# A change to a kernel

A Trainium2 kernel in Tile for eight cores. Each change is traced through the code before it is run; then its result is given, and at the end why.

## The inputs

From the reference program:

~~~python
kernel_name = 'mk_conv_attn_hybrid_d2_conv_nchw256_r4_ddac19'
~~~

The reference program's inputs, by name, type and shape, before any split over the cores:

~~~text
x: bfloat16 [4, 64, 56, 56]
L0_conv_w1c: bfloat16 [32, 64]
L0_conv_b1c: bfloat16 [32]
L0_conv_w2c: bfloat16 [32, 64]
L0_conv_b2c: bfloat16 [32]
L0_conv_w3c: bfloat16 [64, 64]
L0_conv_b3c: bfloat16 [64]
L0_conv_bn1_g: bfloat16 [32]
L0_conv_bn1_b: bfloat16 [32]
L0_conv_bn1_m: bfloat16 [32]
L0_conv_bn1_v: bfloat16 [32]
L0_conv_cw1: bfloat16 [32, 32]
L0_conv_bn2_g: bfloat16 [32]
L0_conv_bn2_b: bfloat16 [32]
L0_conv_bn2_m: bfloat16 [32]
L0_conv_bn2_v: bfloat16 [32]
L0_conv_cw2: bfloat16 [8, 32]
L0_conv_cw2_b: bfloat16 [8]
L1_attn_att_w: bfloat16 [192]
L1_attn_z_w: bfloat16 [64, 128]
L1_attn_z_b: bfloat16 [64]
L1_attn_r_w: bfloat16 [64, 128]
L1_attn_r_b: bfloat16 [64]
L1_attn_f_w: bfloat16 [64, 128]
L1_attn_f_b: bfloat16 [64]
L1_ffn_Wg: bfloat16 [64, 8]
L1_ffn_bg: bfloat16 [8]
L1_ffn_W1: bfloat16 [8, 64, 256]
L1_ffn_b1: bfloat16 [8, 256]
L1_ffn_W2: bfloat16 [8, 256, 64]
L1_ffn_b2: bfloat16 [8, 64]
~~~

## The kernel

This version passes the check below. Parts that the changes do not touch are left out, as marked.

~~~python
import contextlib
import numpy as np
import concourse.bass as bass
from concourse import mybir
AF = mybir.ActivationFunctionType
ALU = mybir.AluOpType
AX = mybir.AxisListType
BF = mybir.dt.bfloat16
HF = mybir.dt.float16
F32 = mybir.dt.float32
NODE = 128
SAFE_LIMIT = 75.0 ** 2 / 128
def input_shard_spec():
    return {"x": (("core_a", "core_b"), None, None, None)}
def _tables():
# ... lines 16 to 21 left out
    same = (g[:, None] == g[None, :]).astype(float) / 64
# ... lines 23 to 49 left out
    off = {n: i * 128 for i, n in enumerate(names)}
# ... lines 51 to 54 left out
def win(t, off, dims):
    a = t[:]
    return bass.AP(tensor=a.tensor, offset=a.offset + off, ap=[list(a.ap[0])] + [list(d) for d in dims])
def dram(t, off, dims):
    a = t[:]
    return bass.AP(tensor=a.tensor, offset=a.offset + off, ap=[list(d) for d in dims])
def _pair_sends(tc, cc, sem, src, dst):
    from concourse.libnrt import PhysicalAddress, get_dma_mask_from_physical, logical_to_physical_core_id
    from concourse.kernels.custom_comms.operand import DstId, remote_transfer
    inc = None
    for arm in tc.SwitchCoreId([mybir.EngineType.Pool], n=NODE):
        lg = arm.logical
        rank = lg % 8
        ps = logical_to_physical_core_id(lg, arm.node_id_4, trn_type="TRN2")
        pd = logical_to_physical_core_id(lg - rank + (rank ^ 1), arm.node_id_4, trn_type="TRN2")
        pa = PhysicalAddress.from_phys(pd)
        mask = get_dma_mask_from_physical(ps, pd)
        n = bin(mask).count("1")
        assert inc in (None, n)
        inc = n
# ... lines 75 to 86 stand in the diff
        V.tensor_copy(idb[:], C("ident"))
        one2 = SL.tile([2, 128], BF, name="one2")
        V.memset(one2[:], 1.0)
# ... lines 90 to 122 stand in the diff
                A.activation(pe[0:n, :], sc[0:n, 0:392], AF.Exp)
                mm(pa[:, 0:392], vsl[0:n, c, :], pe[0:n, :], start=c == 0, stop=c == 24)
            rd = SL.tile([64, 392], F32, name="rd_s")
            V.reciprocal(rd[:], pa[64:128, 0:392])
            V.tensor_tensor(slow[64 * h:64 * h + 64, 392 * b:392 * b + 392], pa[0:64, 0:392], rd[:], op=ALU.mult)
def kernel(tc, ins, outs):
    nc = tc.nc
    V, A, T, G, S = nc.vector, nc.scalar, nc.tensor, nc.gpsimd, nc.sync
    act = A.activation
    mm = T.matmul
    tt = V.tensor_tensor
    arr, off, mk = _tables()
# ... lines 135 to 138 left out
    st = contextlib.ExitStack()
    with st:
        P = st.enter_context(tc.sbuf_pool(name="sb", bufs=1))
        xs = P.tile([128, 34, 56], BF, name="xs")
        xi = x[0]
        ct = P.tile([128, arr.shape[1]], HF, name="ct")
# ... lines 145 to 149 left out
        S.dma_start(out=xs[0:64, 3:17, :], in_=xi[:, 0:14, :])
        A.dma_start(out=xs[64:128, 0:17, :], in_=xi[:, 25:42, :])
        G.dma_start(out=ct[:, 0:512], in_=tab[:, 0:512])
        S.dma_start(out=xs[0:64, 17:34, :], in_=xi[:, 14:31, :])
        A.dma_start(out=xs[64:128, 17:31, :], in_=xi[:, 42:56, :])
        for i, n in enumerate(("w1c", "w2c")):
            G.dma_start(out=wn[32 * i:32 * i + 32, :], in_=ins["L0_conv_" + n][:, :])
        G.dma_start(out=wn[64:128, :], in_=ins["L0_conv_w3c"][:, :])
        A.preload_act_table_set("natural_log_exp_and_others")
        S.dma_start(out=mkt[:], in_=tmk[bass.ds(pid, 1), :].rearrange("o p -> p o"))
        pn = ["bn1_g", "bn1_v", "bn2_g", "bn2_v", "bn1_b", "bn1_m", "bn2_b", "bn2_m", "b1c", "b2c"]
        for i, n in enumerate(pn):
            (G, S)[i % 2].dma_start(out=prow[i:i + 1, :], in_=dram(ins["L0_conv_" + n], 0, [[32, 1], [1, 32]]))
        S.dma_start(out=xs[0:64, 0:3, :], in_=xi[:, 3:0:-1, :])
        A.dma_start(out=xs[64:128, 31:34, :], in_=xi[:, 54:51:-1, :])
        A.dma_start(out=c1[:], in_=dram(ins["L0_conv_cw1"], 0, [[0, 4], [32, 32], [1, 32]]))
        G.dma_start(out=c2[:], in_=dram(ins["L0_conv_cw2"], 0, [[32, 8], [0, 4], [1, 32]]))
        S.dma_start(out=ct[:, 512:], in_=tab[:, 512:])
        def C(n, rows=slice(0, 128), w=128, o=0):
            return ct[rows, off[n] + o:off[n] + o + w]
        eps = P.tile([128, 1], F32, name="eps")
        V.memset(eps[:], 1e-5)
        t1 = P.tile([128, 2, 392], HF, name="t1")
        xta = P.tile([128, 2, 1568], HF, name="xta")
        pr2 = P.tile([128, 8], F32, name="pr2")
        conv = contextlib.ExitStack()
        CP = conv.enter_context(tc.sbuf_pool(name="conv", bufs=1))
# ... lines 177 to 191 left out
        S.dma_start(out=b3row[:], in_=dram(ins["L0_conv_b3c"], 0, [[64, 1], [1, 64]]))
        with tc.psum_pool(name="pp", bufs=1, reuse_waits="tile") as PP:
# ... lines 194 to 214 left out
            pg = PP.tile([128, 2], F32, name="pg")
# ... lines 216 to 251 left out
            pv = PP.tile([128, 2, 512], F32, name="pv")
# ... lines 253 to 305 left out
        S.dma_start(out=arow[:], in_=dram(ins["L1_attn_att_w"], 64, [[64, 1], [1, 128]]))
        wg = P.tile([64, 3, 2, 128], BF, name="wg")
        for i, n in enumerate(("z", "r", "f")):
            S.dma_start(out=wg[:, i, 1, :], in_=ins["L1_attn_%s_w" % n][:, :])
        w1s = P.tile([128, 8, 256], BF, name="w1s")
        w1v = ins["L1_ffn_W1"][:, :, :].rearrange("e d h -> d e h")
        S.dma_start(out=w1s[0:64, :, :], in_=w1v)
        S.dma_start(out=w1s[64:128, :, :], in_=w1v)
        w2s = P.tile([128, 8, 2, 64], BF, name="w2s")
        for cc_ in range(2):
            S.dma_start(out=w2s[:, :, cc_, :], in_=ins["L1_ffn_W2"][:, 128 * cc_:128 * cc_ + 128, :].rearrange("e h d -> h e d"))
        b1n = P.tile([16, 128], BF, name="b1n")
        S.dma_start(out=b1n[:], in_=ins["L1_ffn_b1"][:, :].rearrange("e (c h) -> (e c) h", c=2))
        b2s = P.tile([8, 64], BF, name="b2s")
        S.dma_start(out=b2s[:], in_=ins["L1_ffn_b2"][:, :])
        wgt = P.tile([128, 8], BF, name="wgt")
        for h in range(2):
            S.dma_start(out=wgt[64 * h:64 * h + 64, :], in_=ins["L1_ffn_Wg"][:, :])
        bgb = P.tile([98, 8], BF, name="bgb")
        S.dma_start(out=bgb[:], in_=dram(ins["L1_ffn_bg"], 0, [[0, 98], [1, 8]]))
        a2 = P.tile([1, 2, 64], F32, name="a2")
        ab_ = P.tile([1, 4], F32, name="ab_")
        unsafe_i = P.tile([1, 1], mybir.dt.int32, name="unsafe_i")
        slow = P.tile([128, 784], HF, name="slow")
        srow = P.tile([1, 128], F32, name="srow")
        sfe = P.tile([128, 1], F32, name="sfe")
        prs = P.tile([128, 2], F32, name="prs")
# ... lines 333 to 336 left out
        uv = u[:].rearrange("p (a b) -> p a b", b=56)
        x3f = x3p[:].rearrange("p s a b -> p (s a) b")
        G.tensor_copy(x3f[:, :, 0:3], x3f[:, :, 6:3:-1])
        G.tensor_copy(x3f[:, :, 59:62], x3f[:, :, 57:54:-1])
        x4f = x4[:].rearrange("p s a b -> p s (a b)")
        x3e = x3p[:].rearrange("p s a b -> p s (a b)")
        for kk in range(4):
            for g in range(4):
# ... lines 345 to 350 stand in the diff
        G.tensor_copy(identf[:], C("ident"))
        identb = CP.tile([128, 128], BF, name="identb")
        G.tensor_copy(identb[:], C("ident"))
        mxb = [CP.tile([128, 392], BF, name="mxb%d" % i) for i in range(2)]
        mx = [CP.tile([128, 392], F32, name="mx%d" % i) for i in range(2)]
        mxT = [CP.tile([98, 4, 32], F32, name="mxT%d" % i) for i in range(2)]
        for i in range(2):
            G.memset(mxb[i][64:128, :], 0.0)
# ... lines 359 to 365 stand in the diff
                    k = dy * 7 + slot[min(4 * j + kk, 6)]
                    mm(pl[32 * kk:32 * kk + 32, 0:392], w2bd[:], y2[:, k, :], start=True, stop=stop, skip_group_check=True)
            def sub(eng, o, n, src, dy):
                eng.tensor_tensor(o[:].rearrange("p k (a b) -> p k a b", b=56), uv.unsqueeze(1).to_broadcast([128, n, 7, 56]),
                                  win(src, dy * 62, [[2, n], [62, 7], [1, 56]]), op=ALU.subtract)
# ... lines 371 to 377 stand in the diff
                for i in range(4):
                    M[dy * 7 + i] = de[:, i, :]
            def diffs2(dy):
                do = dt_[dy]
                V.tensor_scalar(do[:], do[:], 0.0, None, op0=ALU.max)
                for i in range(4, 7):
                    M[dy * 7 + i] = do[:, i - 4, :]
            late = []
            def rowmax(blk, q):
                pl = P1.tile([128, 512], F32, name="plm")
                logits(pl, q, True)
                late.append((blk, q, pl))
            def rowmax2():
                for blk, q, pl in late:
# ... lines 392 to 394 left out
                    else:
                        tt(m[:], pl[:, 0:392], m[:], op=ALU.max)
                late.clear()
            def soft(dy):
                blk = int(dy >= NB)
                E = Es[dy] = WP.tile([128, 2, 392], HF, name="E", bufs=7)
                for j in range(2):
                    pl = PQ.tile([128, 512], F32, name="pl", bufs=2)
                    logits(pl, 2 * dy + j, False)
# ... lines 404 to 410 stand in the diff
                    (A if blk and g == 3 else S).dma_start(out=w[:, g].rearrange("p a b -> p (a b)"), in_=src)
            def prod(q):
                dy, j = quads[q]
                n = 128 - 32 * j
                pool = q in pool_q
                eng = G if pool else V
                pd = Pd[q] = WP.tile([128, 2, 1568], HF, name="pdg" if pool else "pd", bufs=2 if pool else 3)
                for s in range(2):
                    xin = win(x4, s * 34 * 62 + dy * 62 + 4 * j, [[62 * 7, 4], [62, 7], [1, 56]])[0:n]
                    win_ = Ws[dy][0:n, :, j, :].rearrange("p g (a b) -> p g a b", b=56)
                    eng.tensor_tensor(pd[0:n, s, :].rearrange("p (g a b) -> p g a b", g=4, b=56), win_, xin, op=ALU.mult)
            def accum(pacc, q, start, stop):
                n = 128 - 32 * quads[q][1]
                for s in range(2):
                    for g in range(4):
                        mm(pacc[32 * g:32 * g + 32, s, 0:392], C("selA", slice(0, n), 32), Pd[q][0:n, s, 392 * g:392 * g + 392],
                           start=start, stop=stop, skip_group_check=True)
            def summed(pS, dy, start, stop):
                for j in range(2):
                    n = 128 - 32 * j
                    for g in range(4):
                        mm(pS[32 * g:32 * g + 32, 0:392], C("selS", slice(0, n), 32, 32 * g), Es[dy][0:n, j, :],
                           start=start and j == 0, stop=stop and j == 1, skip_group_check=True)
            def guard():
                br2 = P.tile([5, 2, 64], BF, name="br2")
                G.tensor_copy(br2[:], brow[:].unsqueeze(1).to_broadcast([5, 2, 64]))
                pgd = PQ.tile([128, 512], F32, name="pgd", tag="pl", bufs=2)
                mm(pgd[:, 0:5], br2[:].rearrange("p a b -> p (a b)"), C("ident", slice(0, 5), 5), start=True, stop=True, skip_group_check=True)
                mm(pgd[:, 6:7], srow[:], onef[:], start=True, stop=True, skip_group_check=True)
                V.tensor_copy(pr2[:, 0:5], pgd[:, 0:5])
# ... lines 441 to 446 stand in the diff
                G.tensor_scalar(ab_[:, 1:2], ab_[:, 1:2], 64.0, None, op0=ALU.mult)
                G.tensor_tensor(ab_[:, 2:3], ab_[:, 0:1], ab_[:, 1:2], op=ALU.add)
                G.tensor_scalar(ab_[:, 3:4], ab_[:, 2:3], SAFE_LIMIT, None, op0=ALU.is_gt)
                G.tensor_copy(unsafe_i[:], ab_[:, 3:4])
                G.tensor_scalar(ab_[:, 3:4], ab_[:, 3:4], -1.0, 1.0, op0=ALU.mult, op1=ALU.add)
                G.tensor_copy(srow[:], ab_[:, 3:4].to_broadcast([1, 128]))
            def residual(P1):
# ... lines 454 to 479 left out
            ET = mybir.EngineType
            with tc.psum_pool(name="p1", bufs=2) as P1, tc.manual_schedule(engines={ET.PE, ET.Activation, ET.DVE}):
# ... lines 482 to 491 left out
                for k in range(0, 49, 2):
                    n = min(2, 49 - k)
                    py = P1.tile([128, 2, 512], F32, name="py")
# ... lines 495 to 507 left out
                        f()
                        m += 1
                    if ahead2 < 7 and k + 2 >= 7 * ahead2:
                        diffs2(ahead2)
                        ahead2 += 1
                    if ahead < 7 and k + 10 >= 7 * ahead:
                        diffs(ahead)
# ... lines 515 to 520 stand in the diff
                        f()
                rowmax2()
            with tc.psum_pool(name="p2", bufs=1) as P2, tc.manual_schedule(engines={ET.PE, ET.Activation, ET.DVE}):
                paccA = P2.tile([128, 2, 512], F32, name="paccA")
                prod(1)
                prod(0)
                mxh = urgent(combine1, 1)
# ... lines 528 to 535 left out
                prod(4)
                accum(paccA, 3, False, False)
                soft(6)
                prod(6)
                accum(paccA, 4, False, False)
                accum(paccA, 1, False, False)
                prod(7)
# ... lines 543 to 562 stand in the diff
                rS = WP.tile([128, 392], F32, name="rS", bufs=1)
# ... lines 564 to 573 stand in the diff
                    mm(paccB[:, s, 0:392], C("ident"), aA[:, s, :], start=False, stop=False, skip_group_check=True)
                prod(12)
# ... lines 576 to 655 stand in the diff
                nf = min(c1_, 24) - c0
# ... lines 657 to 675 stand in the diff
                n = 128 if gr[0] < 24 else 64
                if gr[0] == 0:
                    pac[qb] = PB.tile([128, 2, 512], F32, name="pacc2", tag="acc")
                pacc = pac[qb]
                for j, c in enumerate(gr):
                    for o in range(0, n, 64):
                        for m in range(2):
                            mm(pacc[64 * m:64 * m + 64, o // 64, 0:392], vt[o:o + 64, c, 64 * h + 64 * m:64 * h + 64 * m + 64], pe[o:o + 64, j, :],
                               start=c == 0, stop=c == 24 - o // 64, skip_group_check=True)
                if gr[0] == 24:
                    nu = slice(64 * h, 64 * h + 64)
                    de = slice(64 - 64 * h, 128 - 64 * h)
                    av = PX.tile([128, 392], F32, name="av", bufs=2)
                    V.tensor_copy(av[:], pacc[:, 0, 0:392])
                    tt(av[:], pacc[:, 1, 0:392], av[:], op=ALU.add)
# ... lines 691 to 806 stand in the diff
~~~

## The check

Each version is built for the chip and then run in the instruction-level simulator with its race detector on. The run must end, and the outputs must be finite and agree with the reference within bounds. A version can fail by a data race, a semaphore race, a deadlock, NaN or inf, wrong values, a read of memory that it has not written, or a refusal by the build. The simulator fills memory that was never written with NaN and refuses most reads of bytes that still belong to an earlier tile. Tile gives a tile its slot at its first write; tiles of one tag take their slots in the order in which the code first writes them, while other ready work may be reordered; a deadlock over slots is found when the kernel is built.

## Change 1, to the kernel above

~~~diff
--- before.py
+++ after.py
@@ -75,12 +75,12 @@
         cc.remote_dma_fused([remote_transfer(
             dst_ids=[DstId(rid=pa.rid, pnc=pa.pnc)], dma_engine_mask=mask, remote_sem=sem.sem, src=src, dst=dst)])
     return inc
-def _slow_attention(tc, xall, xta, pr2, C, slow):
+def _slow_attention(tc, PA, xall, xta, pr2, C, slow):
     nc = tc.nc
     V, A, T, G = nc.vector, nc.scalar, nc.tensor, nc.gpsimd
     mm = T.matmul
     chunks = [(128 * c, 128 if c < 24 else 64) for c in range(25)]
-    with tc.sbuf_pool(name="slw", bufs=1) as SL, tc.psum_pool(name="slp", bufs=1) as PL:
+    with tc.sbuf_pool(name="slw", bufs=1) as SL:
         qs = SL.tile([64, 1568], HF, name="qs")
         V.tensor_scalar(qs[:], xta[0:64, 0, :], pr2[0:64, 1:2], pr2[0:64, 0:1], op0=ALU.mult, op1=ALU.add)
         idb = SL.tile([128, 128], BF, name="idb")
@@ -90,33 +90,33 @@
         vsl = SL.tile([128, 25, 128], HF, name="vsl")
         V.memset(vsl[:, :, 64:128], 1.0)
         for c, (o, n) in enumerate(chunks):
-            pv = PL.tile([128, 64], HF, name="pv_s")
+            pv = PA.tile([128, 64], HF, name="pv_s", tag="sc")
             T.transpose(pv[0:n, :], xall[0:64, o:o + n], C("ident", slice(0, 64), 64))
             V.tensor_copy(vsl[0:n, c, 0:64], pv[0:n, :])
         for qb in range(4):
             h, b = divmod(qb, 2)
-            mm4 = SL.tile([98, 4, 2], F32, name="mm4")
+            mm4 = SL.tile([98, 4, 4], F32, name="mm4")
             nm = SL.tile([98, 4, 2], BF, name="nm")
             for t in range(4):
                 q0 = 392 * qb + 98 * t
-                for k in range(2):
-                    ps = PL.tile([98, 4, 512], F32, name="ps_s")
-                    for j in range(4):
-                        mm(ps[:, j, 0:392], qs[:, q0:q0 + 98], xall[0:64, 1568 * k + 392 * j:1568 * k + 392 * j + 392], start=True, stop=True)
-                    V.tensor_reduce(mm4[:, t, k:k + 1], ps[:, :, 0:392], axis=AX.XY, op=ALU.max)
+                for k in range(4):
+                    ps = PA.tile([98, 3, 512], F32, name="ps_s", tag="sc")
+                    for j in range(2):
+                        mm(ps[:, j, 0:392], qs[:, q0:q0 + 98], xall[0:64, 784 * k + 392 * j:784 * k + 392 * j + 392], start=True, stop=True)
+                    V.tensor_reduce(mm4[:, t, k:k + 1], ps[:, 0:2, 0:392], axis=AX.XY, op=ALU.max)
             m1 = SL.tile([98, 4, 1], F32, name="m1")
-            V.tensor_tensor(m1[:], mm4[:, :, 0:1], mm4[:, :, 1:2], op=ALU.max)
+            V.tensor_reduce(m1[:], mm4[:], axis=AX.X, op=ALU.max)
             V.tensor_scalar(m1[:], m1[:], -1.0, None, op0=ALU.mult)
             V.tensor_copy(nm[:, :, 0:1], m1[:])
             V.tensor_tensor(nm[:, :, 1:2], m1[:], nm[:, :, 0:1], op=ALU.subtract)
-            pn = PL.tile([2, 392], BF, name="pn_s")
+            pn = PA.tile([2, 392], BF, name="pn_s", tag="sc")
             for t in range(4):
                 T.transpose(pn[:, 98 * t:98 * t + 98], nm[:, t, :], idb[0:98, 0:98])
             nr = SL.tile([2, 392], BF, name="nr")
             V.tensor_copy(nr[:], pn[:])
-            pa = PL.tile([128, 512], F32, name="pa_s")
+            pa = PA.tile([128, 512], F32, name="pa_s", tag="sc")
+            sc = PA.tile([128, 512], F32, name="sc_s", tag="sc")
             for c, (o, n) in enumerate(chunks):
-                sc = PL.tile([128, 512], F32, name="sc_s")
                 mm(sc[0:n, 0:392], xall[0:64, o:o + n], qs[:, 392 * qb:392 * qb + 392], start=True, stop=False)
                 mm(sc[0:n, 0:392], one2[:, 0:n], nr[:], start=False, stop=True)
                 pe = SL.tile([128, 392], BF, name="pe_s")
@@ -345,6 +345,13 @@
                 n = 62 * (13 if g == 3 else 7)
                 o = kk if g == 0 else 0
                 S.dma_start(out=x4f[32 * kk:32 * kk + 32, :, 434 * g - kk + o:434 * g - kk + n], in_=x3e[32 * g:32 * g + 32, :, o:n])
+        wgT = P.tile([128, 3, 2, 64], BF, name="wgT")
+        b1T = P.tile([128, 16], F32, name="b1T")
+        vt = P.tile([128, 25, 192], HF, name="vt")
+        G.memset(vt[:, :, 64:128], 1.0)
+        for i in range(3):
+            G.tensor_copy(wg[:, i, 0, 0:64], wg[:, i, 1, 64:128])
+            G.tensor_copy(wg[:, i, 0, 64:128], wg[:, i, 1, 0:64])
         quads = [(dy, j) for dy in range(7) for j in range(2)]
         NB = 4
         identf = CP.tile([128, 128], F32, name="identf")
@@ -359,7 +366,7 @@
         slot = [0, 4, 1, 5, 2, 6, 3]
         with tc.sbuf_pool(name="wp", bufs=2) as WP, tc.psum_pool(name="pq", bufs=1) as PQ:
             M, Es, Ws, Pd = {}, {}, {}, {}
-            pool_q = (1, 5, 9)
+            pool_q = (1, 5, 9, 11)
             def logits(pl, q, stop):
                 dy, j = quads[q]
                 for kk in range(4):
@@ -371,7 +378,7 @@
             dt_ = {}
             def diffs(dy):
                 de = WP.tile([128, 4, 392], HF, name="de", bufs=3)
-                do = dt_[dy] = WP.tile([128, 3, 392], HF, name="do", bufs=3)
+                do = dt_[dy] = WP.tile([128, 3, 392], HF, name="do", bufs=2)
                 sub(V, de, 4, vp, dy)
                 V.tensor_scalar(de[:], de[:], 0.0, None, op0=ALU.max)
                 sub(G if dy in (1, 2, 3, 4, 5) else V, do, 3, vs, dy)
@@ -404,7 +411,7 @@
                     for kk in range(4):
                         mm(pl[32 * kk:32 * kk + 32, 0:392], C("negbc", w=32, o=32 * kk), mxb[blk][:], start=False, stop=True, skip_group_check=True)
                     act(E[:, j, :], pl[:, 0:392], AF.Exp)
-                w = Ws[dy] = WP.tile([128, 4, 2, 392], HF, name="w", bufs=6)
+                w = Ws[dy] = WP.tile([128, 4, 2, 392], HF, name="w", bufs=5)
                 st_ = E[:].ap[0][0]
                 for g in range(4):
                     src = bass.AP(tensor=E[:].tensor, offset=E[g:g + 1].offset, ap=[[4 * st_, 32], [0, 4], [1, 784]])
@@ -441,6 +448,15 @@
                 V.tensor_copy(sfe[:], pgd[:, 6:7])
                 G.tensor_scalar(pr2[:, 5:7], pr2[:, 3:5], 0.5, None, op0=ALU.mult)
                 G.tensor_scalar(prs[:], pr2[:, 0:2], sfe[:], None, op0=ALU.mult)
+            def wprep():
+                pgt = PQ.tile([128, 3, 2, 64], BF, name="pgt", tag="pl", bufs=2)
+                for i in range(3):
+                    for j in range(2):
+                        T.transpose(pgt[:, i, j, :], wg[:, i, j, :], identb[0:64, 0:64])
+                V.tensor_copy(wgT[:], pgt[:])
+                pb1 = PQ.tile([128, 16], BF, name="pb1", tag="pl", bufs=2)
+                T.transpose(pb1[:], b1n[:], identb[0:16, 0:16])
+                V.tensor_copy(b1T[:], pb1[:])
             def guard0():
                 V.tensor_reduce(ab_[:, 0:1], a2[:, 0, :], axis=AX.X, op=ALU.add)
                 V.tensor_reduce(ab_[:, 1:2], a2[:, 1, :], axis=AX.X, op=ALU.max)
@@ -515,6 +531,8 @@
                         ahead += 1
                     if k == 20:
                         guard()
+                    if k == 24:
+                        wprep()
                 for _, f in bg:
                     rowmax2()
                     if f:
@@ -543,20 +561,22 @@
                 accum(paccA, 6, False, False)
                 accum(paccA, 7, False, False)
                 prod(9)
+                prod(11)
                 pSA = P2.tile([128, 512], F32, name="pSA")
                 pSB = P2.tile([128, 512], F32, name="pSB")
                 paccB = P2.tile([128, 2, 512], F32, name="paccB")
-                for dy in range(NB):
-                    summed(pSA, dy, dy == 0, dy == NB - 1)
-                for dy in range(NB, 7):
-                    summed(pSB, dy, dy == NB, False)
                 pal = PQ.tile([128, 512], F32, name="pal", tag="pl", bufs=2)
                 mm(pal[:, 0:392], C("selS", slice(0, 64)), mxb[0][0:64, :], start=True, stop=False)
                 mm(pal[:, 0:392], C("nselS", slice(0, 64)), mxb[1][0:64, :], start=False, stop=True)
                 al = WP.tile([128, 392], HF, name="al", bufs=1)
                 act(al[:], pal[:, 0:392], AF.Exp)
+                for dy in range(NB):
+                    summed(pSA, dy, dy == 0, dy == NB - 1)
                 prod(8)
+                for dy in range(NB, 7):
+                    summed(pSB, dy, dy == NB, False)
                 accum(paccB, 8, True, False)
+                prod(10)
                 sA = WP.tile([128, 392], HF, name="sA", bufs=1)
                 tt(sA[:], pSA[:, 0:392], al[:], op=ALU.mult)
                 mm(pSB[:, 0:392], C("ident"), sA[:], start=False, stop=True, skip_group_check=True)
@@ -564,10 +584,7 @@
                 act(rS[:], pSB[:, 0:392], AF.Ln)
                 act(rS[:], rS[:], AF.Exp, scale=-1.0)
                 accum(paccA, 5, False, True)
-                prod(10)
                 accum(paccB, 10, False, False)
-                prod(11)
-                accum(paccB, 11, False, False)
                 aA = WP.tile([128, 2, 392], HF, name="aA", bufs=1)
                 tt(aA[:], paccA[:, :, 0:392], al[:].unsqueeze(1).to_broadcast([128, 2, 392]), op=ALU.mult)
                 for s in range(2):
@@ -576,80 +593,76 @@
                 accum(paccB, 12, False, False)
                 accum(paccB, 9, False, False)
                 prod(13)
+                accum(paccB, 11, False, False)
                 accum(paccB, 13, False, True)
                 tn = WP.tile([128, 2, 392], HF, name="tn", bufs=1)
                 tt(tn[:], paccB[:, :, 0:392], rS[:].unsqueeze(1).to_broadcast([128, 2, 392]), op=ALU.mult)
                 tt(t1[:], tn[:], xres[:], op=ALU.add)
         conv.close()
         AT = st.enter_context(tc.sbuf_pool(name="att", bufs=1))
-        t1b = AT.tile([128, 784], HF, name="t1b")
-        with tc.psum_pool(name="p3", bufs=1) as P3:
-            pc_ = P3.tile([128, 2, 512], F32, name="pc_")
-            for so in range(2):
-                for si in range(2):
-                    mm(pc_[:, so, 0:392], C("Csame" if so == si else "Cdiff"), t1[:, si, :], start=si == 0, stop=si == 1)
-            sq = AT.tile([128, 2, 392], BF, name="sq")
-            act(sq[:], pc_[:, :, 0:392], AF.Square)
-            pvar = P3.tile([128, 512], F32, name="pvar")
-            for s in range(2):
-                mm(pvar[:, 0:392], C("J32"), sq[:, s, :], start=s == 0, stop=s == 1)
-            rs = AT.tile([128, 392], F32, name="rs")
-            act(rs[:], pvar[:, 0:392], AF.Ln, bias=eps[:])
-            act(rs[:], rs[:], AF.Exp, scale=-0.5)
-            xn = AT.tile([128, 2, 392], HF, name="xn")
-            tt(xn[:], pc_[:, :, 0:392], rs[:].unsqueeze(1).to_broadcast([128, 2, 392]), op=ALU.mult)
-            prl = P3.tile([128, 4, 512], F32, name="prl")
-            for s in range(2):
-                for g in range(4):
-                    mm(prl[:, g, 0:392], C("R%d" % s, slice(32 * g, 32 * g + 32)), xn[32 * g:32 * g + 32, s, :],
-                       start=s == 0, stop=s == 1, skip_group_check=True)
-            xo = xta[:, 0, :].rearrange("p (g n) -> p g n", g=4)
-            act(xo[:, 0:2, :], prl[:, 0:2, 0:392], AF.Copy)
-            V.tensor_copy(xo[:, 2:4, :], prl[:, 2:4, 0:392])
+        ET = mybir.EngineType
+        sq = AT.tile([128, 2, 2, 196], BF, name="sq")
+        rs = AT.tile([128, 2, 196], F32, name="rs")
+        xn = AT.tile([128, 2, 2, 196], HF, name="xn")
+        t1b = [AT.tile([128, 392], HF, name="t1b%d" % b) for b in range(2)]
+        with tc.psum_pool(name="p3", bufs=2, reuse_waits="tile") as P3:
+            for f in range(2):
+                fs = slice(196 * f, 196 * f + 196)
+                pc_ = P3.tile([128, 2, 256], F32, name="pc_")
+                for so in range(2):
+                    for si in range(2):
+                        mm(pc_[:, so, 0:196], C("Csame" if so == si else "Cdiff"), t1[:, si, fs], start=si == 0, stop=si == 1)
+                act(sq[:, f], pc_[:, :, 0:196], AF.Square)
+                pvar = P3.tile([128, 512], F32, name="pvar")
+                for s in range(2):
+                    mm(pvar[:, 0:196], C("J32"), sq[:, f, s, :], start=s == 0, stop=s == 1)
+                act(rs[:, f, :], pvar[:, 0:196], AF.Ln, bias=eps[:])
+                act(rs[:, f, :], rs[:, f, :], AF.Exp, scale=-0.5)
+                tt(xn[:, f], pc_[:, :, 0:196], rs[:, f, :].unsqueeze(1).to_broadcast([128, 2, 196]), op=ALU.mult)
+                xo = xta[:, 0, :].rearrange("p (g n) -> p g n", g=4)
+                for k in range(2):
+                    prl = P3.tile([128, 2, 256], F32, name="prl%d" % k)
+                    for s in range(2):
+                        for g in (2 * k, 2 * k + 1):
+                            mm(prl[:, g % 2, 0:196], C("R%d" % s, slice(32 * g, 32 * g + 32)), xn[32 * g:32 * g + 32, f, s, :],
+                               start=s == 0, stop=s == 1, skip_group_check=True)
+                    if k:
+                        V.tensor_copy(xo[:, 2 * k:2 * k + 2, fs], prl[:, :, 0:196])
+                    else:
+                        act(xo[:, 2 * k:2 * k + 2, fs], prl[:, :, 0:196], AF.Copy)
+        A.preload_act_table_set("exp_and_others")
         with tc.collective(replica_groups=[list(range(8))], shared_outs=[xta[:, 1, :]], sems=1, stream="pair") as cc:
             inc = _pair_sends(tc, cc, cc.sems[0], xta[:, 0, :], xta[:, 1, :])
             cc.wait_inc(cc.sems[0], inc, acquire=[xta[:, 1, :]])
         qt = AT.tile([128, 1568], HF, name="qt")
-        V.tensor_scalar(qt[:], xta[:, 0, :], prs[:, 1:2], prs[:, 0:1], op0=ALU.mult, op1=ALU.add)
-        xh = AT.tile([128, 784], HF, name="xh")
-        cat = AT.tile([128, 2, 784], HF, name="cat")
-        for h in range(2):
-            a = 64 * h
-            b = 64 * (1 - h)
-            G.tensor_copy(xh[a:a + 64, :], xta[a:a + 64, 0, 784 * h:784 * h + 784])
-            G.tensor_copy(cat[b:b + 64, h, :], xta[b:b + 64, 0, 784 * h:784 * h + 784])
-        for i in range(3):
-            G.tensor_copy(wg[:, i, 0, 0:64], wg[:, i, 1, 64:128])
-            G.tensor_copy(wg[:, i, 0, 64:128], wg[:, i, 1, 0:64])
-        vt = AT.tile([128, 25, 192], HF, name="vt")
-        G.memset(vt[:, :, 64:128], 1.0)
-        wgT = AT.tile([128, 3, 2, 64], BF, name="wgT")
-        b1T = AT.tile([128, 16], F32, name="b1T")
-        identb2 = AT.tile([128, 128], BF, name="identb2")
-        G.tensor_copy(identb2[:], C("ident"))
+        for k in (0, 2, 1, 3):
+            V.tensor_scalar(qt[:, 392 * k:392 * k + 392], xta[:, 0, 392 * k:392 * k + 392], prs[:, 1:2], prs[:, 0:1], op0=ALU.mult, op1=ALU.add)
+        tl = lambda n, shape, dt: [AT.tile(shape, dt, name=n + str(b)) for b in range(2)]
+        xh = tl("xh", [128, 392], HF)
+        cat = tl("cat", [128, 2, 392], HF)
+        for b in range(2):
+            for h in range(2):
+                src = 784 * h + 392 * b
+                G.tensor_copy(xh[b][64 * h:64 * h + 64, :], xta[64 * h:64 * h + 64, 0, src:src + 392])
+                o = 64 * (1 - h)
+                G.tensor_copy(cat[b][o:o + 64, h, :], xta[o:o + 64, 0, src:src + 392])
+        zrf = tl("zrf", [128, 3, 392], HF)
+        ab = tl("ab", [128, 2, 392], HF)
+        cen = tl("cen", [128, 392], HF)
+        sq2 = tl("sq2", [128, 392], BF)
+        xn2 = tl("xn2", [128, 392], HF)
+        wrow = tl("wrow", [8, 2, 392], HF)
+        wbe = tl("wbe", [128, 8, 2, 392], HF)
+        gat = AT.tile([128, 2, 8, 392], BF, name="gat")
+        ot = AT.tile([128, 2, 392], BF, name="ot")
         xall = xta[:].rearrange("p a b -> p (a b)")
-        unsafe = nc.values_load(unsafe_i[0:1, 0:1], min_val=0, max_val=1)
-        with tc.If(unsafe > 0):
-            _slow_attention(tc, xall, xta, pr2, C, slow)
-        with tc.psum_pool(name="pa", bufs=2) as PA, tc.psum_pool(name="pb_", bufs=1) as PB, tc.sbuf_pool(name="pp_", bufs=3) as PX:
-            pgt = PB.tile([128, 3, 2, 64], BF, name="pgt", tag="acc")
-            for i in range(3):
-                for j in range(2):
-                    T.transpose(pgt[:, i, j, :], wg[:, i, j, :], identb2[0:64, 0:64])
-            V.tensor_copy(wgT[:], pgt[:])
-            pb1 = PB.tile([128, 16], BF, name="pb1", tag="acc")
-            T.transpose(pb1[:], b1n[:], identb2[0:16, 0:16])
-            V.tensor_copy(b1T[:], pb1[:])
-            ptb = PA.tile([128, 3, 512], F32, name="ptb", tag="sc")
-            for h in range(2):
-                for gg in range(2):
-                    g = 2 * h + gg
-                    for s in range(2):
-                        mm(ptb[64 * h:64 * h + 64, gg, 0:392], C("R%d" % s, slice(32 * g, 32 * g + 32), 64),
-                           t1[32 * g:32 * g + 32, s, :], start=s == 0, stop=s == 1, skip_group_check=True)
-            V.tensor_copy(t1b[:].rearrange("p (g n) -> p g n", g=2), ptb[:, 0:2, 0:392])
-            for c0, c1_ in ((0, 12), (12, 25)):
-                pvt = PA.tile([128, 13, 64], HF, name="pvt", tag="sc")
+        with tc.psum_pool(name="pa", bufs=2) as PA, tc.psum_pool(name="pb_", bufs=1) as PB, tc.sbuf_pool(name="pp_", bufs=3) as PX, \
+                tc.collective(replica_groups=[list(range(8))], shared_outs=[gat[:]], sems=2, stream="gather") as cc, \
+                tc.manual_schedule(engines={ET.PE, ET.Activation}):
+            def slot(shape, dt=F32):
+                return PA.tile(shape, dt, name="sc", tag="sc")
+            def values(c0, c1_):
+                pvt = slot([128, 13, 64], HF)
                 for c in range(c0, c1_):
                     n = 128 if c < 24 else 64
                     T.transpose(pvt[0:n, c - c0, :], xall[0:64, 128 * c:128 * c + n], C("ident", slice(0, 64), 64))
@@ -657,19 +670,25 @@
                 o = win(vt, c0 * 192, [[192, nf], [128, 2], [1, 64]])
                 V.tensor_scalar(o, pvt[:, 0:nf, :].unsqueeze(2).to_broadcast([128, nf, 2, 64]), sfe[:], None, op0=ALU.mult)
                 if c1_ == 25:
-                    V.tensor_scalar(vt[0:64, 24, 0:64], pvt[0:64, 12, :], sfe[0:64, :], None, op0=ALU.mult)
-                    V.tensor_scalar(vt[0:64, 24, 128:192], pvt[0:64, 12, :], sfe[0:64, :], None, op0=ALU.mult)
+                    V.tensor_scalar(win(vt, 24 * 192, [[128, 2], [1, 64]])[0:64], pvt[0:64, 24 - c0, :].unsqueeze(1).to_broadcast([64, 2, 64]),
+                                    sfe[0:64, :], None, op0=ALU.mult)
             groups = [[3 * i, 3 * i + 1, 3 * i + 2] for i in range(8)] + [[24]]
             steps = [(qb, gr) for qb in (0, 2, 1, 3) for gr in groups]
             scs, pac = {}, {}
             def scores(i):
                 qb, gr = steps[i]
-                scs[i] = sc = PA.tile([128, 3, 512], F32, name="sc", tag="sc")
+                scs[i] = sc = slot([128, 3, 512])
                 n = 128 if gr[0] < 24 else 64
                 for j, c in enumerate(gr):
                     rr = slice(64 * (c % 2), 64 * (c % 2) + 64)
                     for o in range(0, n, 64):
                         mm(sc[o:o + 64, j, 0:392], xall[rr, 128 * c + o:128 * c + o + 64], qt[rr, 392 * qb:392 * qb + 392], start=True, stop=True)
+            def probs(i):
+                qb, gr = steps[i]
+                n = 128 if gr[0] < 24 else 64
+                pe = PX.tile([128, 3, 392], BF, name="pe")
+                act(pe[0:n, 0:len(gr), :], scs.pop(i)[0:n, 0:len(gr), 0:392], AF.Exp)
+                return pe
             def attend(i, pe):
                 qb, gr = steps[i]
                 h, b = divmod(qb, 2)
@@ -691,116 +710,186 @@
                     rd = PX.tile([128, 392], F32, name="rd", bufs=2)
                     V.reciprocal(rd[nu, :], av[de, :])
                     tt(rd[nu, :], av[nu, :], rd[nu, :], op=ALU.mult)
-                    tt(cat[nu, h, 392 * b:392 * b + 392], rd[nu, :], slow[nu, 392 * b:392 * b + 392], op=ALU.add)
-            scores(0)
-            scores(1)
-            for i, (qb, gr) in enumerate(steps):
-                n = 128 if gr[0] < 24 else 64
-                pe = PX.tile([128, 3, 392], BF, name="pe")
-                act(pe[0:n, 0:len(gr), :], scs.pop(i)[0:n, 0:len(gr), 0:392], AF.Exp)
-                if i + 2 < len(steps):
-                    scores(i + 2)
-                attend(i, pe)
-        FT = st.enter_context(tc.sbuf_pool(name="ffn", bufs=1))
-        xn2 = FT.tile([128, 784], HF, name="xn2")
-        zrf = FT.tile([128, 3, 784], HF, name="zrf")
-        ab = FT.tile([128, 2, 784], HF, name="ab")
-        wrow = FT.tile([8, 1568], HF, name="wrow")
-        wbe = FT.tile([128, 8, 2, 784], HF, name="wbe")
-        with tc.psum_pool(name="pz", bufs=1) as PZ:
-            for b in range(2):
-                sl = slice(392 * b, 392 * b + 392)
-                pz = PZ.tile([128, 3, 512], F32, name="pz")
+                    tt(cat[b][nu, h, :], rd[nu, :], slow[nu, 392 * b:392 * b + 392], op=ALU.add)
+            def terms(b):
+                return [("1", t1b[b][:]), ("h", xh[b][:]), ("h", zrf[b][:, 0, :]), ("h", ab[b][:, 0, :]), ("h", ab[b][:, 1, :])]
+            def gates(b):
+                pz = slot([128, 3, 512])
                 for i in range(3):
                     for h in range(2):
-                        mm(pz[64 * h:64 * h + 64, i, 0:392], wgT[:, i, h, :], cat[:, h, sl], start=True, stop=True)
-                act(zrf[:, 0, sl], pz[:, 0, 0:392], AF.Tanh, bias=pr2[:, 2:3])
+                        mm(pz[64 * h:64 * h + 64, i, 0:392], wgT[:, i, h, :], cat[b][:, h, :], start=True, stop=True)
+                yield
+                act(zrf[b][:, 0, :], pz[:, 0, 0:392], AF.Tanh, bias=pr2[:, 2:3])
                 for i in (1, 2):
-                    act(zrf[:, i, sl], pz[:, i, 0:392], AF.Tanh, bias=pr2[:, 4 + i:5 + i], scale=0.5)
-                tt(ab[:, 0, sl], zrf[:, 1, sl], xh[:, sl], op=ALU.mult)
-                tt(ab[:, 1, sl], zrf[:, 2, sl], zrf[:, 0, sl], op=ALU.mult)
-            pc2 = PZ.tile([128, 2, 512], F32, name="pc2")
-            terms = lambda sl: [("1", t1b[:, sl]), ("h", xh[:, sl]), ("h", zrf[:, 0, sl]), ("h", ab[:, 0, sl]), ("h", ab[:, 1, sl])]
+                    act(zrf[b][:, i, :], pz[:, i, 0:392], AF.Tanh, bias=pr2[:, 4 + i:5 + i], scale=0.5)
+                tt(ab[b][:, 0, :], zrf[b][:, 1, :], xh[b][:], op=ALU.mult)
+                tt(ab[b][:, 1, :], zrf[b][:, 2, :], zrf[b][:, 0, :], op=ALU.mult)
+            def center(b):
+                pc2 = slot([128, 3, 512])
+                for i, (w, a) in enumerate(terms(b)):
+                    mm(pc2[:, 0, 0:392], C("C2" if w == "1" else "C2h"), a, start=i == 0, stop=i == 4)
+                yield
+                act(sq2[b][:], pc2[:, 0, 0:392], AF.Square)
+                V.tensor_copy(cen[b][:], pc2[:, 0, 0:392])
+            route_ = {}
+            def route(b):
+                pg = slot([98, 3, 512])
+                onesh = win(ct, off["J64"], [[64, 2]])
+                for c in range(4):
+                    mm(pg[:, 0, 2 * c:2 * c + 2], sq2[b][:, 98 * c:98 * c + 98], onesh, start=True, stop=True, skip_group_check=True)
+                for c in range(4):
+                    for h in range(2):
+                        mm(pg[:, 1 + h, 8 * c:8 * c + 8], cen[b][64 * h:64 * h + 64, 98 * c:98 * c + 98], wgt[64 * h:64 * h + 64, :], start=True, stop=True, skip_group_check=True)
+                yield
+                nw = lambda n, s=[98, 8], dt=F32: PX.tile(s, dt, name=n, bufs=1)
+                ve, yi, ta = nw("ve"), nw("yi", dt=mybir.dt.int32), nw("ta")
+                V.tensor_scalar(ve[:], pg[:, 0, 0:8], 1e-5, None, op0=ALU.add)
+                V.tensor_scalar(yi[:], ve[:].bitcast(mybir.dt.int32), 1, None, op0=ALU.logical_shift_right)
+                V.tensor_scalar(yi[:], yi[:], -1, 0x5f3759df, op0=ALU.mult, op1=ALU.add)
+                y = yi[:].bitcast(F32)
+                for it in range(3):
+                    tt(ta[:], y, y, op=ALU.mult)
+                    tt(ta[:], ta[:], ve[:], op=ALU.mult)
+                    V.tensor_scalar(ta[:], ta[:], -0.5, 1.5, op0=ALU.mult, op1=ALU.add)
+                    yn = nw("yn%d" % it)
+                    tt(yn[:], y, ta[:], op=ALU.mult)
+                    y = yn[:]
+                rb = nw("rb", [98, 8, 64], HF)
+                V.tensor_copy(rb[:], y.unsqueeze(2).to_broadcast([98, 8, 64]))
+                route_[b] = rb
+                lg = nw("lg", [98, 4, 2, 8])
+                y4 = y.rearrange("p (c h) -> p c h", h=2)
+                for h in range(2):
+                    tt(lg[:, :, h, :], pg[:, 1 + h, 0:32].rearrange("p (c e) -> p c e", e=8), y4[:, :, h:h + 1].to_broadcast([98, 4, 8]), op=ALU.mult)
+                lgf = lg[:].rearrange("p c h e -> p (c h) e")
+                tt(lgf, lgf, bgb[:].unsqueeze(1).to_broadcast([98, 8, 8]), op=ALU.add)
+                s8 = nw("s8", [98, 8, 8])
+                for i in range(8):
+                    V.max(s8[:, i, :], lgf[:, i, :])
+                dd = nw("dd", [98, 8, 1])
+                tt(dd[:], s8[:, :, 0:1], s8[:, :, 1:2], op=ALU.subtract)
+                bc = lambda a: a.to_broadcast([98, 8, 8])
+                ge, se = nw("ge", [98, 8, 8]), nw("se", [98, 8, 8])
+                tt(ge[:], lgf, bc(s8[:, :, 0:1]), op=ALU.is_ge)
+                tt(se[:], lgf, bc(s8[:, :, 1:2]), op=ALU.is_ge)
+                route_[b] = rb, nw, dd, ge, se, bc
+            def route2(b):
+                rb, nw, dd, ge, se, bc = route_[b]
+                yield
+                th = nw("th", [98, 8, 1])
+                act(th[:], dd[:], AF.Tanh, scale=0.5)
+                w2_ = nw("w2_", [98, 8, 1])
+                V.tensor_scalar(w2_[:], th[:], -0.5, 0.5, op0=ALU.mult, op1=ALU.add)
+                tt(ge[:], ge[:], bc(th[:]), op=ALU.mult)
+                tt(ge[:], ge[:], bc(w2_[:]), op=ALU.add)
+                wd = nw("wd", [98, 8, 8], HF)
+                tt(wd[:], ge[:], se[:], op=ALU.mult)
+                route_[b] = (rb, wd)
+            def spread(b):
+                rb = route_[b][0]
+                pr_ = slot([128, 3, 512])
+                rbf = rb[:].rearrange("p (c h) n -> p c (h n)", h=2)
+                for c in range(4):
+                    mm(pr_[:, 0, 98 * c:98 * c + 98], rbf[:, c, :], C("ident", slice(0, 98), 98), start=True, stop=True, skip_group_check=True)
+                yield
+                tt(xn2[b][:], cen[b][:], pr_[:, 0, 0:392], op=ALU.mult)
+            def weights(b):
+                rb, wd = route_[b]
+                pw_ = slot([8, 2, 1024], HF)
+                for h in range(2):
+                    for c in range(4):
+                        T.transpose(pw_[:, h, 98 * c:98 * c + 98], wd[:, 2 * c + h, :], C("ident", slice(0, 98), 98))
+                yield
+                V.tensor_copy(wrow[b][:], pw_[:, :, 0:392])
+                ps_ = wrow[b][:].ap[0][0]
+                for e in range(8):
+                    src = bass.AP(tensor=wrow[b][:].tensor, offset=wrow[b][e:e + 1].offset, ap=[[ps_, 1], [0, 128], [1, 784]])
+                    S.dma_start(out=wbe[b][:, e].rearrange("p h n -> p (h n)"), in_=src)
+            phs, hws, pos = {}, {}, {}
+            ffn = [(b, e, c) for b in range(2) for e in range(8) for c in range(2)]
+            def ffn_in(i):
+                b, e, c = ffn[i]
+                phs[i] = ph = slot([128, 2, 512])
+                for h in range(2):
+                    for o in (0, 64):
+                        mm(ph[o:o + 64, h, 0:392], w1s[64 * h:64 * h + 64, e, 128 * c + o:128 * c + o + 64], xn2[b][64 * h:64 * h + 64, :], start=True, stop=True)
+            def ffn_act(i):
+                b, e, c = ffn[i]
+                hg = PX.tile([128, 2, 392], HF, name="hg", bufs=6)
+                act(hg[:], phs.pop(i)[:, :, 0:392], AF.Gelu, bias=b1T[:, 2 * e + c:2 * e + c + 1])
+                hw = hws[i] = PX.tile([128, 2, 392], HF, name="hw", bufs=6)
+                tt(hw[:], hg[:], wbe[b][:, e, :, :], op=ALU.mult)
+            def ffn_out(i):
+                b, e, c = ffn[i]
+                if e + c == 0:
+                    pos[b] = PB.tile([128, 2, 512], F32, name="po", tag="acc")
+                po = pos[b]
+                hw = hws.pop(i)
+                for h in range(2):
+                    for o in (0, 64):
+                        mm(po[64 * h:64 * h + 64, o // 64, 0:392], w2s[o:o + 64, e, c, :], hw[o:o + 64, h, :],
+                           start=e + c == 0, stop=e == 7 and c == 1 and o == 64, skip_group_check=True)
+                if e == 6 and c == 1:
+                    for w, a in terms(b):
+                        mm(po[:, 0, 0:392], C("ident" if w == "1" else "identh"), a, start=False, stop=False, skip_group_check=True)
+                    for h in range(2):
+                        mm(po[64 * h:64 * h + 64, 0, 0:392], b2s[:], wrow[b][:, h, :], start=False, stop=False, skip_group_check=True)
+                if e == 7 and c == 1:
+                    oa = PX.tile([128, 392], F32, name="oa", bufs=1)
+                    V.tensor_copy(oa[:], po[:, 0, 0:392])
+                    tt(ot[:, b, :], po[:, 1, 0:392], oa[:], op=ALU.add)
+                    inc = cc.remote_dma_broadcast_einops(gat[:, b], ot[:, b, :], remote_sem=cc.sems[b], repeat="R p f -> S p R f")
+                    cc.wait_inc(cc.sems[b], inc, acquire=[gat[:, b]])
+                    for r in range(8):
+                        o = outs[0][r // 2].rearrange("c (q n) w -> c q (n w)", q=4)
+                        o = o[:, 2 * (r % 2):2 * (r % 2) + 2, 392 * b:392 * b + 392].transpose([1, 0, 2])
+                        S.dma_start(out=o, in_=gat[:, b, r, :])
+            def attn(i):
+                scores(i)
+                yield
+                pe = probs(i)
+                yield
+                attend(i, pe)
+            def expert(i):
+                ffn_in(i)
+                yield
+                ffn_act(i)
+                yield
+                if i % 16 >= 2:
+                    ffn_out(i - 2)
+                if i % 16 == 15:
+                    ffn_out(i - 1)
+                    ffn_out(i)
+            def run(items):
+                n = len(items)
+                for j in range(-2, n):
+                    if j >= 0:
+                        next(items[j], None)
+                    if j + 2 < n:
+                        next(items[j + 2])
+                    if j >= 0:
+                        next(items[j], None)
+            values(0, 12)
+            run([attn(i) for i in range(4)])
+            unsafe = nc.values_load(unsafe_i[0:1, 0:1], min_val=0, max_val=1)
+            with tc.If(unsafe > 0):
+                _slow_attention(tc, PA, xall, xta, pr2, C, slow)
+            ptb = slot([128, 3, 512])
+            for h in range(2):
+                for b in range(2):
+                    g = 2 * h + b
+                    for s in range(2):
+                        mm(ptb[64 * h:64 * h + 64, b, 0:392], C("R%d" % s, slice(32 * g, 32 * g + 32), 64),
+                           t1[32 * g:32 * g + 32, s, :], start=s == 0, stop=s == 1, skip_group_check=True)
             for b in range(2):
-                sl = slice(392 * b, 392 * b + 392)
-                for i, (w, a) in enumerate(terms(sl)):
-                    mm(pc2[:, b, 0:392], C("C2" if w == "1" else "C2h"), a, start=i == 0, stop=i == 4)
-            sq2 = FT.tile([128, 2, 392], BF, name="sq2")
-            act(sq2[:], pc2[:, :, 0:392], AF.Square)
-            pv2 = PZ.tile([128, 2, 512], F32, name="pv2")
-            for b in range(2):
-                mm(pv2[:, b, 0:392], C("J64"), sq2[:, b, :], start=True, stop=True)
-            rs2 = FT.tile([128, 2, 392], F32, name="rs2")
-            act(rs2[:], pv2[:, :, 0:392], AF.Ln, bias=eps[:])
-            act(rs2[:], rs2[:], AF.Exp, scale=-0.5)
-            tt(xn2[:].rearrange("p (b n) -> p b n", b=2), pc2[:, :, 0:392], rs2[:], op=ALU.mult)
-        with tc.psum_pool(name="pg_", bufs=1) as PG:
-            pgl = PG.tile([98, 2, 512], F32, name="pgl")
-            for c in range(8):
-                for h in range(2):
-                    mm(pgl[:, h, 8 * c:8 * c + 8], xn2[64 * h:64 * h + 64, 98 * c:98 * c + 98], wgt[64 * h:64 * h + 64, :], start=True, stop=True)
-            lg = FT.tile([98, 2, 8, 8], F32, name="lg")
-            tt(lg[:], pgl[:, :, 0:64].rearrange("p h (c e) -> p h c e", e=8), win(bgb, 0, [[0, 2], [0, 8], [1, 8]]), op=ALU.add)
-            lgf = lg[:].rearrange("p h c e -> p (h c) e")
-            s8 = FT.tile([98, 16, 8], F32, name="s8")
-            for i in range(16):
-                V.max(s8[:, i, :], lgf[:, i, :])
-            dd = FT.tile([98, 16, 1], F32, name="dd")
-            tt(dd[:], s8[:, :, 0:1], s8[:, :, 1:2], op=ALU.subtract)
-            th = FT.tile([98, 16, 1], F32, name="th")
-            act(th[:], dd[:], AF.Tanh, scale=0.5)
-            w2_ = FT.tile([98, 16, 1], F32, name="w2_")
-            V.tensor_scalar(w2_[:], th[:], -0.5, 0.5, op0=ALU.mult, op1=ALU.add)
-            ge = FT.tile([98, 16, 8], F32, name="ge")
-            se = FT.tile([98, 16, 8], F32, name="se")
-            bc = lambda a: a.to_broadcast([98, 16, 8])
-            tt(ge[:], lgf, bc(s8[:, :, 0:1]), op=ALU.is_ge)
-            tt(se[:], lgf, bc(s8[:, :, 1:2]), op=ALU.is_ge)
-            tt(ge[:], ge[:], bc(th[:]), op=ALU.mult)
-            tt(ge[:], ge[:], bc(w2_[:]), op=ALU.add)
-            wd = FT.tile([98, 16, 8], HF, name="wd")
-            tt(wd[:], ge[:], se[:], op=ALU.mult)
-            pwt = PG.tile([128, 98], HF, name="pwt")
-            T.transpose(pwt[:], wd[:].rearrange("p a b -> p (a b)"), C("ident", slice(0, 98), 98))
-            wT = FT.tile([128, 98], HF, name="wT")
-            V.tensor_copy(wT[:], pwt[:])
-            for c in range(16):
-                (S, A)[c % 2].dma_start(out=wrow[:, 98 * c:98 * c + 98], in_=wT[8 * c:8 * c + 8, :])
-            for e in range(8):
-                S.dma_start(out=wbe[:, e].rearrange("p h n -> p (h n)"), in_=wrow[e:e + 1, :].partition_broadcast(128) if False else
-                            bass.AP(tensor=wrow[:].tensor, offset=wrow[e:e + 1, :].offset, ap=[[wrow[:].ap[0][0], 1], [0, 128], [1, 1568]]))
-        gat = FT.tile([128, 2, 8, 392], BF, name="gat")
-        ot = FT.tile([128, 2, 392], BF, name="ot")
-        with tc.psum_pool(name="pf", bufs=3) as PF, tc.psum_pool(name="po", bufs=1) as PO, tc.sbuf_pool(name="hx", bufs=8) as HX, \
-                tc.collective(replica_groups=[list(range(8))], shared_outs=[gat[:]], sems=2, stream="gather") as cc:
-            for b in range(2):
-                po = PO.tile([128, 2, 512], F32, name="po")
-                sl = slice(392 * b, 392 * b + 392)
-                for i, (w, a) in enumerate(terms(sl)):
-                    mm(po[:, 0, 0:392], C("ident" if w == "1" else "identh"), a, start=i == 0, stop=False, skip_group_check=True)
-                for h in range(2):
-                    mm(po[64 * h:64 * h + 64, 0, 0:392], b2s[:], wrow[:, 784 * h + 392 * b:784 * h + 392 * b + 392], start=False, stop=False, skip_group_check=True)
-                for e in range(8):
-                    for c in range(2):
-                        ph = PF.tile([128, 2, 512], F32, name="ph")
-                        for h in range(2):
-                            for o in (0, 64):
-                                mm(ph[o:o + 64, h, 0:392], w1s[64 * h:64 * h + 64, e, 128 * c + o:128 * c + o + 64], xn2[64 * h:64 * h + 64, sl], start=True, stop=True)
-                        hg = HX.tile([128, 2, 392], HF, name="hg")
-                        act(hg[:], ph[:, :, 0:392], AF.Gelu, bias=b1T[:, 2 * e + c:2 * e + c + 1])
-                        hw = HX.tile([128, 2, 392], HF, name="hw", bufs=3)
-                        tt(hw[:], hg[:], wbe[:, e, :, sl], op=ALU.mult)
-                        last = e == 7 and c == 1
-                        for h in range(2):
-                            for o in (0, 64):
-                                mm(po[64 * h:64 * h + 64, o // 64, 0:392], w2s[o:o + 64, e, c, :], hw[o:o + 64, h, :],
-                                   start=o == 64 and e == 0 and c == 0, stop=last, skip_group_check=True)
-                oa = HX.tile([128, 392], F32, name="oa", bufs=1)
-                V.tensor_copy(oa[:], po[:, 0, 0:392])
-                tt(ot[:, b, :], po[:, 1, 0:392], oa[:], op=ALU.add)
-                inc = cc.remote_dma_broadcast_einops(gat[:, b], ot[:, b, :], remote_sem=cc.sems[b], repeat="R p f -> S p R f")
-                cc.wait_inc(cc.sems[b], inc, acquire=[gat[:, b]])
-                for r in range(8):
-                    o = outs[0][r // 2].rearrange("c (q n) w -> c q (n w)", q=4)
-                    o = o[:, 2 * (r % 2):2 * (r % 2) + 2, 392 * b:392 * b + 392].transpose([1, 0, 2])
-                    (S, A)[r % 2].dma_start(out=o, in_=gat[:, b, r, :])
+                V.tensor_copy(t1b[b][:], ptb[:, b, 0:392])
+            values(12, 25)
+            items = [attn(i) for i in range(4, 36)]
+            for f, p in ((gates, 19), (center, 22), (route, 25), (spread, 30), (route2, 32), (weights, 35)):
+                items.insert(p, f(0))
+            run(items)
+            A.preload_act_table_set("gelu_and_others")
+            items = [expert(i) for i in range(32)]
+            for f, p in ((gates, 4), (center, 7), (route, 10), (spread, 14), (route2, 16), (weights, 19)):
+                items.insert(p, f(1))
+            run(items)
~~~

### Trace

1. Hunks, in order.
- `_slow_attention` takes its PSUM from `PA`, tag "sc"; `ps_s` shrinks to [98,3,512]; `mm4` widens to four columns; `pa` and `sc` are taken once per `qb`.
- `wgT`, `b1T`, `vt` and the `wg` swap move to the front; the swap runs on Pool.
- `pool_q` gains 11, `do` goes to 2 buffers, `w` to 5.
- `wprep` is added, with `pgt` and `pb1` on tag "pl", called at `k == 24`.
- `prod(10)`, `prod(11)`, `summed` and `pal` are reordered.
- The p3 block is split into `f` halves with one-bank tiles `pc_`, `pvar`, `prl0`, `prl1`, bufs=2.
- `t1b`, `xh`, `cat`, `zrf` and others become per-`b` tiles.
- Attention, gates, routing and FFN become generators driven by `run`, on "sc" (3 banks × 2) and "acc" (2 banks).

2. Slow path slots. "sc" has two slots of 6 KiB. `run([attn(i) for i in range(4)])` ends with every score tile popped by `probs`, so both slots come free. Inside, `pv_s`, `ps_s` and `pn_s` each end at their copy or reduce; then `pa` and `sc` hold both slots until the last chunk. The next `qb` asks for `ps_s` only after those reads. The four maxima cover 784·k for k=0..3, which is 3136 columns. This closes.

3. `prod(11)` on Pool, tag `pdg`, bufs=2, first-write order 1, 5, 9, 11. It needs the slot of 5, freed by `accum(paccA, 5, False, True)`. That matmul group needs only `prod(5)`, earlier on Pool, and the PE lines before it need `al`, `sA` and `prod(8)`, none on Pool after 11. No cycle. On `pd` (3 buffers), `prod(10)` takes the slot of 6, already accumulated; 12 takes 7; 13 takes 8. These also close.

4. `w` at 5: `soft(6)` needs the slot of dy=1, read by `prod(2)` and `prod(3)`. `accum(paccA, 3, ...)` stands before it; the place of `prod(2)` is in left-out lines. `do` at 2: `diffs(6)` fires at k=32 and waits on the read of `M[34]` at k=34. Nothing printed shows that read waiting on later DVE work; lines 495 to 507 are left out.

5. `wprep`: `wg[:, i, 0, ...]` is written by the Pool copies and slot 1 by the DMAs, both before it in code. `identb` is written before the call. Each output is a BF transpose into a BF tile. No unwritten read.

6. p3 banks: four tags × 2 buffers × one bank is 8 banks, so it fits. `pc_` is [128,2,256] F32, 2048 bytes, both `so` halves in one bank. Order: so=0 si=0 (start), so=0 si=1, so=1 si=0 (start), so=1 si=1. The second start clears the bits of a group that is already finished; its data stay. This one is sound.

7. `prl%d` is also [128,2,256] F32: 256·4 = 1024 bytes per half, 2048 in all, one bank. Does the same reasoning hold? The loops are `for s in range(2): for g in (2 * k, 2 * k + 1):` with `start=s == 0`. Trip f=0, k=0:
- s=0, g=0: start; writes columns 0:196 on all 128 partitions and sets their bits.
- s=0, g=1: start; writes columns 256:452 on all 128 partitions.
- s=1, g=0: no start; targets columns 0:196.
- s=1, g=1: no start; targets columns 256:452.

The Trainium skill's PSUM page states that `first_mm` clears the written bits of the whole 2 KiB bank on the quadrants it writes. So the second matmul clears the bits of columns 0:196, while group g=0 is still open. The third finds them clear and overwrites. The s=0 product for g=0 is lost. The fourth finds its bits set and adds correctly.

8. Middle and last trips. k=1 does the same to g=2 and spares g=3; f=1 repeats both on the other 196 columns. So in `xo` groups 0 and 2 hold only the `R1` term, in every column. The removed code had `prl` at [128,4,512], one bank per g, so the interleaving there was harmless. `skip_group_check=True` means the group check does not stop it.

9. Does the lost term matter? `R0` and `R1` are in left-out table lines, but `ptb` sums both over s to make `t1b` from the same layout, with its two b in separate banks and each sum closed before the next. Both terms are part of the value. `xta[:, 0, :]` then feeds the pair exchange, `qt`, `vt` through `values`, `xh` and `cat`: half of the positions are wrong. The values stay finite, since an overwrite leaves a plain matmul result.

10. A second aspect of the same lines: g=0 and g=1 use rows 0-31 and 32-63, two row tiles, into one bank × quadrant. The PSUM page says software must keep different row tiles off one bank at the same time, and nothing stands between these matmuls but queue order. That is a possible collision, dependent on overlap and on whether the detector models it.

11. Generator order. First run, final positions: gates 19, center 22, route 25, spread 30, route2 32, weights 35. `gates(0)` issues at j=17; `cat[0]` is complete with step 17, item 13. `route` phase 2 at 25 sets the six-tuple; `spread` reads index 0 at 28; `route2` unpacks at 30 and sets the pair at 32; `weights` unpacks at 33. Second run: expert 16 sits at 22, its `ffn_in` at j=20 after `xn2[1]` at 14, its `ffn_act` at 22 after `weights` at 19. All ordered.

12. `po`: the four starts at e=c=0 are on distinct bank × quadrant pairs; bank 0 never gets `stop=True`, but the skill says `last_mm` behaves as no flag. The row halves `o` go to separate banks. In `route`, each single-matmul group in bank 0 is complete by itself, and the `1 + h` banks split the row tiles. No fault there.

13. Weighing. The overwrite in `prl` occurs on every schedule, because PE runs its matmuls in program order. The row-tile collision is only possible. The deadlock questions found no cycle in printed lines. The expected outcome is finite but wrong outputs, from groups 0 and 2 of the normalized input losing their s=0 half.

Verdict before the run: it gives wrong values (chance of passing: 5 in 100).

### Result

The version failed with a data race.

~~~text
concourse.bass_interp.WorkerRaceCondition: Worker process crashed during simulation: 1 (exit code 1), 2 (exit code 1), 3 (exit code 1), 4 (exit code 1), 5 (exit code 1), 6 (exit code 1), 7 (exit code 1), 8 (exit code 1)
Worker 1 raised bass_rust.PsumBankConflict: PSUM bank conflict (core 0): PE WRITE(prl0_1110) and the earlier PE WRITE(prl0_1110) both use PSUM bank 4, partitions 0-31, and nothing orders them: the earlier instruction is PE instruction #940 and engine PE is only synchronized with PE instructions through #938. PSUM collision: two Tensor Engine matmuls from different row tiles (stationary operands at SBUF partitions 0 and 32, tiling mode 32x128) write the same PSUM bank quadrant (partitions 0-127 and 0-127) without ordering. The PE array runs different row tiles of one tiling mode concurrently; o [cut]
Prior Instruction I-1111 :  PE Matmult wait:S[DVE_88]>=112 out=[dt.float32@prl0_1110_set:[[512, 128], [1, 196]]] in=[dt.float16@xn_1092_set:[[784, 32], [1, 196]], dt.float16@ct_100_set+896:[[2304, 32], [1, 128]]] start_tensor_calc=True stop_tensor_calc=False tile_size=(32, 128) tile_position=(0, 0) ldweights=False  layer=timed_kernel
Current Instruction I-1112 :  PE Matmult out=[dt.float32@prl0_1110_set+256:[[512, 128], [1, 196]]] in=[dt.float16@xn_1092_set+25088:[[784, 32], [1, 196]], dt.float16@ct_100_set+74624:[[2304, 32], [1, 128]]] start_tensor_calc=True stop_tensor_calc=False tile_size=(32, 128) tile_position=(32, 0) ldweights=False  layer=timed_kernel
Prior Instruction Traceback:
File "kernel.py", line 627, in kernel
mm(prl[:, g % 2, 0:196], C("R%d" % s, slice(32 * g, 32 * g + 32)), xn[32 * g:32 * g + 32, f, s, :],
~~~

## Trying a fix

Step 10 found it: I-1111 and I-1112 are the `s=0` matmuls of `g=0` and `g=1`, stationary partitions 0 and 32, both in bank 4 of `prl0_1110`. Each `g` needs its own bank, which also cures step 7's lost sums.

~~~diff
--- before.py
+++ after.py
@@ -622,5 +622,5 @@
                 xo = xta[:, 0, :].rearrange("p (g n) -> p g n", g=4)
                 for k in range(2):
-                    prl = P3.tile([128, 2, 256], F32, name="prl%d" % k)
+                    prl = P3.tile([128, 2, 512], F32, name="prl%d" % k, bufs=1)
                     for s in range(2):
                         for g in (2 * k, 2 * k + 1):
~~~

With 512 columns per half, each `g` has a bank of its own, so neither its row tile nor its start flag meets another group. Two banks each for `pc_`, `pvar`, `prl0` and `prl1` make eight. The second `f` waits for the copies of the first, with no cycle. Later printed matmuls keep row tiles in separate banks or quadrants. The unrun attention, routing and expert code remains the risk. Chance of passing: 82 in 100.

The patched version passed the check.

The run confirms that the one-line patch passes the whole check; the patched version was not run on a chip. It cures the fault, since each `g % 2` now writes a bank of its own, and adds no wait inside a half. It gives up the second buffer of `prl0` and `prl1`, so the second `f` waits for the first half's copies. The check reported no fault at another place.

## Why change 1 failed

The PSUM page of the Trainium skill gives the rule: matmuls of different row tiles may not access one PSUM bank at the same time, and software must keep them apart. A chip would be harmed: the page records error 1004 at four or more fp32 columns per matmul, and these write 196. Before the change `prl` was `[128, 4, 512]`, one bank per g.

The trace in hindsight. Step 10 named the exact pair, but called it "a possible collision, dependent on overlap and on whether the detector models it", and step 13 ranked it below the overwrite. What was assumed is that a race needs an observed overlap. The check reports accesses that nothing orders, and queue order does not order row tiles that the array runs concurrently. The report is therefore certain, and it comes at the second matmul, before any output is compared.

The overwrite of steps 7 and 8 follows from the PSUM page, but its outcome was not run. The patched version removes its condition too, since the two groups no longer share a bank.

To carry over. When PSUM tiles are shrunk so that two column ranges share a 2 KiB bank, compare the stationary operands' start partitions of the matmuls that write them: different row tiles of one tiling mode that write the same 32-partition quadrant of that bank, with no wait or explicit drain between them, are a bank conflict. Then check whether a start clears another group that is still open.
